# A change to a kernel

A Trainium2 kernel in Tile for eight cores. Each change is traced through the code before it is run; then its result is given, and at the end why.

## The inputs

From the reference program:

~~~python
kernel_name = 'mk_seq_postln_d1_jaxref_r8_398a40'
~~~

The reference program's inputs, by name, type and shape, before any split over the cores:

~~~text
L0_attn_x: bfloat16 [2, 1024, 128]
L0_attn_wq: bfloat16 [128, 128]
L0_attn_wk: bfloat16 [128, 128]
L0_attn_wv: bfloat16 [128, 128]
L0_attn_wgq: bfloat16 [128, 64]
L0_attn_wgk: bfloat16 [128, 64]
L0_attn_wgv: bfloat16 [128, 64]
L0_attn_r_out_w: bfloat16 [64, 128]
L0_attn_gate_local_w: bfloat16 [16, 8]
L0_attn_gate_remote_w: bfloat16 [16, 8]
L0_attn_w_out: bfloat16 [128, 128]
L0_ffn_w1_w: bfloat16 [512, 128]
L0_ffn_w1_s: bfloat16 [512]
L0_ffn_w2_w: bfloat16 [512, 128]
L0_ffn_w2_s: bfloat16 [512]
L0_ffn_h1_w: bfloat16 [512, 512]
L0_ffn_h1_s: bfloat16 [512]
L0_ffn_h2_w: bfloat16 [512, 512]
L0_ffn_h2_s: bfloat16 [512]
L0_ffn_w3_w: bfloat16 [128, 512]
L0_ffn_w3_s: bfloat16 [128]
~~~

## The kernel

This version passes the check below.

~~~python
import numpy as np
import ml_dtypes
from concourse import bass, mybir
from concourse.replica_groups import get_cc_xor_peer_info
BF = mybir.dt.bfloat16
F32 = mybir.dt.float32
ACT = mybir.ActivationFunctionType
OP = mybir.AluOpType
NEG = -1.0e30
EPS = 1e-5
SC = 1.0 / float(np.sqrt(8.0))
def input_shard_spec():
    return {"L0_attn_x": ("core_a", None, None)}
def _tables():
    p = np.arange(128)
    a = {}
    a["ident"] = np.eye(128, dtype=np.float32)
    key = (p % 32)[:, None]
    q = np.arange(32)[None, :]
    prev = np.where(key > q, 0.0, NEG)
    own = np.where(key <= q, 0.0, NEG)
    pat = np.concatenate([prev, own], 1)
    first = np.concatenate([np.full_like(prev, NEG), own], 1)
    a["mask"] = np.concatenate([first, pat], 1)
    a["hm"] = (((p // 8) % 4)[:, None] == np.arange(4)[None, :]).astype(np.float32)
    a["hm8"] = ((p // 8)[:, None] == np.arange(8)[None, :]) / 16.0
    lat = np.zeros((16, 4, 128), np.float32)
    for c in range(4):
        for g in range(16):
            lat[g, c, :] = np.where((p % 64) > 16 * c + g, NEG, 0.0)
    a["lat"] = lat.reshape(16, 512)
    qg = np.zeros((16, 256), np.float32)
    for g in range(16):
        qg[g, 16 * g : 16 * g + 16] = 1.0
    a["qg"] = qg
    d = np.arange(128)
    a["vm"] = (((d // 8) % 4)[None, :] == (p // 32)[:, None]).astype(np.float32)
    a["bd"] = ((d // 8)[None, :] == (p // 8)[:, None]).astype(np.float32)
    d64 = np.arange(64)
    gv = np.zeros((128, 4, 64), np.float32)
    for hp in range(4):
        gv[:, hp, :] = (d64 // 8)[None, :] == (2 * hp + p // 64)[:, None]
    a["gv"] = gv.reshape(128, 256) / 16.0
    def pack(names):
        off, o, cols = {}, 0, []
        for n in names:
            w = a[n].shape[1]
            off[n] = (o, w)
            o += w
            cols.append(a[n])
        return np.ascontiguousarray(np.concatenate(cols, 1)).astype(ml_dtypes.bfloat16), off
    return pack(["ident", "mask", "hm", "hm8"]), pack(["vm", "bd", "gv"]), pack(["lat"]), qg.astype(ml_dtypes.bfloat16)
def kernel(tc, ins, outs):
    nc = tc.nc
    out = outs[0]
    ET = mybir.EngineType
    i_ = {k.replace("L0_attn_", "").replace("L0_ffn_", ""): v[tuple([slice(None)] * len(v.shape))] for k, v in ins.items()}
    x = i_["x"]
    (ca_np, ca_off), (cb_np, cb_off), (cl_np, cl_off), qg_np = _tables()
    ca_dram = nc.inline_tensor(ca_np, name="const_a")
    cb_dram = nc.inline_tensor(cb_np, name="const_b")
    cl_dram = nc.inline_tensor(cl_np, name="const_l")
    qg_dram = nc.inline_tensor(qg_np, name="const_q")
    WA, WB = ca_np.shape[1], cb_np.shape[1]
    with tc.manual_schedule(), tc.sbuf_pool(name="sb", bufs=1) as sb, tc.psum_pool(name="ps", bufs=1) as ps:
        tiles = {}
        def T(name, shape, dt=BF):
            if name not in tiles:
                tiles[name] = sb.tile(shape, dt, name=name)
            return tiles[name]
        bank = [ps.tile([128, 512], F32, name=f"bank{k}") for k in range(8)]
        every = T("every", [128, 7, 256])
        xall = T("xall", [128, 1056])
        xT = T("xT", [128, 288])
        cl = T("cl", [80, 512])
        gqT = T("gqT", [80, 256])
        gkx = T("gkx", [80, 4, 2, 64])
        ca = T("ca", [128, WA])
        cb = T("cb", [128, WB])
        wq, wk, wv = (T(n, [128, 128]) for n in ("wq", "wk", "wv"))
        wgq, wgk, wgv = (T(n, [128, 64]) for n in ("wgq", "wgk", "wgv"))
        r_out = T("r_out", [64, 128])
        w_out = T("w_out", [128, 128])
        gcol = T("gcol", [128, 2, 1])
        w1T, w2T = (T(n, [128, 1, 512]) for n in ("w1T", "w2T"))
        h1T, h2T = (T(n, [128, 4, 512]) for n in ("h1T", "h2T"))
        w3T = T("w3T", [128, 4, 128])
        s_bf = T("s_bf", [128, 4, 4])
        s3 = T("s3", [128, 128])
        warm = T("warm", [128, 512])
        Vm = T("Vm", [128, 9, 128])
        eps = T("eps", [128, 1], F32)
        tiny = T("tiny", [128, 1], F32)
        nc.sync.dma_start(out=ca[:], in_=ca_dram[:, :])
        nc.sync.dma_start_transpose(out=xall[:, 32:1056].rearrange("p (o t) -> p o t", o=1), in_=x[0])
        nc.gpsimd.dma_start(out=wk[:], in_=i_["wk"])
        nc.gpsimd.dma_start(out=wq[:], in_=i_["wq"])
        nc.gpsimd.dma_start(out=wgq[:], in_=i_["wgq"])
        nc.vector.memset(warm[:], 0.0)
        nc.scalar.preload_act_table_set("natural_log_exp_and_others")
        nc.scalar.activation(out=tiny[:], in_=warm[:, 0:1], func=ACT.Exp)
        nc.sync.dma_start(out=wv[:], in_=i_["wv"])
        nc.scalar.dma_start(out=cb[:], in_=cb_dram[:, :])
        nc.scalar.dma_start(out=wgk[:], in_=i_["wgk"])
        nc.scalar.dma_start(out=wgv[:], in_=i_["wgv"])
        nc.sync.dma_start(out=cl[64:80, :], in_=cl_dram[:, :])
        nc.scalar.dma_start(out=gqT[64:80, :], in_=qg_dram[:, :])
        with nc.allow_non_contiguous_dma(reason="per-partition scalars"):
            for k, n in enumerate(["gate_local_w", "gate_remote_w"]):
                nc.gpsimd.dma_start(out=gcol[:, k, :], in_=i_[n].rearrange("h (d o) -> (h d) o", o=1))
        nc.sync.dma_start_transpose(out=w1T[:], in_=i_["w1_w"])
        nc.sync.dma_start_transpose(out=w2T[:], in_=i_["w2_w"])
        nc.sync.dma_start_transpose(out=h1T[:], in_=i_["h1_w"])
        nc.sync.dma_start_transpose(out=h2T[:], in_=i_["h2_w"])
        nc.sync.dma_start_transpose(out=w3T[:], in_=i_["w3_w"])
        def A(n):
            o, w = ca_off[n]
            return ca[:, o : o + w]
        def B(n):
            o, w = cb_off[n]
            return cb[:, o : o + w]
        ident = A("ident")
        vmask = B("vm")
        gvmask = B("gv").rearrange("p (h d) -> p h d", d=64)
        def mm(o, lhsT, rhs, start=False, stop=True, **kw):
            nc.tensor.matmul(o, lhsT=lhsT, rhs=rhs, start=start, stop=stop, skip_group_check=True, **kw)
        def spin(b, n, w=512):
            for _ in range(n):
                mm(bank[b][:, 512 - w : 512], warm[:, 0:128], warm[:, 0:w], start=True)
        c_dve = nc.vector.partition_id() % 4
        nc.vector.memset(xall[:, 0:32], 0.0)
        nc.vector.memset(Vm[:], 0.0)
        nc.vector.memset(eps[:], EPS)
        nc.vector.memset(every[:], 0.0)
        chk = T("chk", [128, 512], F32)
        nc.vector.memset(chk[64:128, 256:512], 0.0)
        hm = T("hm", [128, 4], F32)
        mask0 = T("mask0", [128, 64])
        gcf = T("gcf", [128, 2], F32)
        wgb = T("wgb", [128, 2, 128])
        s_f = T("s_f", [128, 4, 4], F32)
        w3s = T("w3s", [128, 4, 128])
        gcat = T("gcat", [128, 4, 128])
        pooled = T("pooled", [128, 2, 64])
        tree = xall[:, 32:1056].rearrange("p (n j) -> p n j", j=16)
        for w in (8, 4, 2):
            nxt = T(f"tree{w}", [128, 64, w], F32)
            nc.gpsimd.tensor_tensor(out=nxt[:], in0=tree[:, :, 0:w], in1=tree[:, :, w : 2 * w], op=OP.add)
            tree = nxt
        nc.gpsimd.tensor_tensor(
            out=pooled[:], in0=tree[:, :, 0].unsqueeze(1).to_broadcast([128, 2, 64]),
            in1=tree[:, :, 1].unsqueeze(1).to_broadcast([128, 2, 64]), op=OP.add,
        )
        nc.gpsimd.tensor_copy(out=gcf[:], in_=gcol[:, :, 0])
        for k in range(2):
            nc.gpsimd.tensor_scalar(out=wgb[:, k, :], in0=B("bd"), scalar1=gcf[:, k : k + 1], scalar2=None, op0=OP.mult)
        nc.gpsimd.tensor_scalar(out=gcat[:, :, 64:128], in0=gvmask, scalar1=16.0, scalar2=None, op0=OP.mult)
        nc.gpsimd.dma_start(out=r_out[:], in_=i_["r_out_w"])
        nc.gpsimd.dma_start(out=w_out[:], in_=i_["w_out"])
        with nc.allow_non_contiguous_dma(reason="per-partition scales"):
            for k, n in enumerate(["w1_s", "w2_s", "h1_s", "h2_s"]):
                nc.gpsimd.dma_start(out=s_bf[:, k, :], in_=i_[n].rearrange("(c p) -> p c", p=128))
        nc.gpsimd.dma_start(out=s3[:], in_=i_["w3_s"].rearrange("(o d) -> o d", o=1).to_broadcast([128, 128]))
        nc.gpsimd.tensor_copy(out=s_f[:], in_=s_bf[:])
        for k in range(4):
            nc.gpsimd.tensor_tensor(out=w3s[:, k, :], in0=w3T[:, k, :], in1=s3[:], op=OP.mult)
        nc.vector.tensor_copy(out=xT[:], in_=xall[:, bass.ds(c_dve * 256, 288)])
        nc.vector.tensor_copy(out=hm[:], in_=A("hm"))
        o0, _ = ca_off["mask"]
        nc.vector.tensor_copy(out=mask0[:], in_=ca[:, bass.ds((c_dve + 3) // 4 * 64 + o0, 64)])
        xo = xT[:, 32:288]
        spin(7, 4)
        Qp, Kp, GQp = bank[7][:, 0:256], bank[4:6], bank[7][0:64, 256:512]
        S = bank[0:4]
        def mask_init(r):
            mm(
                S[r][:, 64:512].rearrange("p (b w) -> p b w", w=64), ident,
                A("mask")[:, 64:128].unsqueeze(1).to_broadcast([128, 7, 64]), start=True, stop=False,
            )
        def score(r):
            for kb in range(-1, 8):
                lo = max(0, 64 * kb + 32)
                hi = min(512, 64 * kb + 96)
                q0, q1 = max(0, 32 * kb), min(256, 32 * kb + 64)
                mm(S[r][:, lo:hi], Km[32 * r : 32 * r + 32, kb + 1, :, :], qT[32 * r : 32 * r + 32, q0:q1])
        for r in range(4):
            mask_init(r)
        for k in range(2):
            mm(Kp[k][:, 0:288], wk[:], xT[:], start=True)
        mm(Qp, wq[:], xo, start=True)
        mm(GQp, wgq[:], xo)
        for r in range(4):
            mm(S[r][:, 0:64], ident, mask0[:], stop=False)
        Km = T("Km", [128, 9, 4, 32])
        qT = T("qT", [128, 256])
        kv = [k[:, 0:288].rearrange("p (b w) -> p b w", w=32) for k in Kp]
        km = []
        for h in range(2):
            km.append(nc.scalar.activation(out=Km[:, :, h, :], in_=kv[0], func=ACT.Copy, scale=hm[:, h : h + 1]))
        for h in range(2, 4):
            k = nc.vector.tensor_scalar(out=Km[:, :, h, :], in0=kv[1], scalar1=hm[:, h : h + 1], scalar2=None, op0=OP.mult)
            for o in km[:2]:
                tc.declare_no_dep(k.ins, o.ins, reason="disjoint head columns of Km")
        nc.scalar.activation(out=qT[:], in_=Qp, func=ACT.Copy)
        nc.scalar.activation(out=gqT[0:64, :], in_=GQp, func=ACT.Copy)
        PG = bank[4]
        Vb = [PG[:, 192:480], bank[6][:, 0:288]]
        wvv = wv[:].rearrange("p (r h d) -> p r h d", r=4, h=4)
        for heads in ((1, 2, 3), (0,)):
            for kb in range(9):
                for h in heads:
                    mm(
                        Vb[min(h, 1)][32 * h : 32 * h + 32, 32 * kb : 32 * kb + 32].rearrange("p (r d) -> p r d", d=8),
                        xT[:, 32 * kb : 32 * kb + 32], wvv[:, :, h, :], start=True, tile_position=(0, 32 * h),
                    )
        vc = []
        for h in range(4):
            p0 = 32 * h
            dst = Vm[p0 : p0 + 32].rearrange("p k (r c) -> p (k r) c", c=32)[:, :, 8 * h : 8 * h + 8]
            src = Vb[min(h, 1)][p0 : p0 + 32].rearrange("p (k d) -> p k d", d=8)
            if h < 1:
                vc.append(nc.scalar.activation(out=dst, in_=src, func=ACT.Copy))
            else:
                v = nc.vector.tensor_copy(out=dst, in_=src)
                for o in vc:
                    tc.declare_no_dep(v.ins, o.ins, reason="different partitions of Vm")
        nc.vector.tensor_copy(
            out=gkx[64:80].rearrange("p h a n -> p h (a n)"),
            in_=cl[64:80, bass.ds(c_dve * 128, 128)].unsqueeze(1).to_broadcast([16, 4, 128]),
        )
        PT = [T(f"PT{r}", [128, 512]) for r in range(4)]
        PR = [T(f"PR{g}", [128, 2, 256]) for g in range(2)]
        ez = T("ez", [128, 512], F32)
        for r in range(3):
            score(r)
        mm(PG[:, 128:192], pooled[:].rearrange("p a n -> p (a n)"), wgv[:], start=True)
        mm(PG[0:64, 64:128], wgk[:], pooled[:, 0, :])
        score(3)
        nc.vector.tensor_tensor(
            out=gkx[0:64].rearrange("p h a n -> p (h a) n"), in0=PG[0:64, 64:128].unsqueeze(1).to_broadcast([64, 8, 64]),
            in1=A("hm8")[0:64, :].unsqueeze(2).to_broadcast([64, 8, 64]), op=OP.mult,
        )
        nc.vector.tensor_tensor(
            out=gcat[:, :, 0:64], in0=PG[:, 128:192].unsqueeze(1).to_broadcast([128, 4, 64]), in1=gvmask, op=OP.mult,
        )
        onesbd = vmask[:, 0:32]
        OD = bank[6]
        def attend(r):
            P = PT[r]
            o = OD[32 * r : 32 * r + 32, 0:256]
            dn = OD[32 * r : 32 * r + 32, 256:512]
            for kb in (0, 2, 4, 6, -1, 1, 3, 5, 7):
                lo = max(0, 64 * kb + 32)
                hi = min(512, 64 * kb + 96)
                q0, q1 = max(0, 32 * kb), min(256, 32 * kb + 64)
                mm(o[:, q0:q1], Vm[:, kb + 1, 32 * r : 32 * r + 32], P[:, lo:hi], start=(kb == 0), stop=(kb % 2 != 0), tile_position=(0, 32 * r))
            Pv = P[:].rearrange("p (b w) -> p b w", w=64)
            dv = dn.rearrange("p (b w) -> p b w", w=32)
            mm(dv, onesbd, Pv[:, :, 32:64], stop=False, tile_position=(0, 32 * r))
            mm(dv, onesbd, Pv[:, :, 0:32], tile_position=(0, 32 * r))
        for r in range(4):
            nc.scalar.activation(out=PT[r][:], in_=S[r][:], func=ACT.Exp, scale=SC)
        Zp = bank[7]
        attend(0)
        for k in range(2):
            mm(Zp[:, 256 * k : 256 * k + 256], wgb[:, k, :], qT[:], start=(k == 0))
        nc.scalar.activation(out=ez[:], in_=Zp[:], func=ACT.Exp, scale=-1.0)
        Sr = bank[0:2]
        def remote_scores():
            for hp in range(4):
                g, pp = hp // 2, hp % 2
                mm(Sr[g][:, 256 * pp : 256 * pp + 256], gkx[:, hp].rearrange("p a n -> p (a n)"), gqT[:], start=(pp == 0))
        remote_scores()
        for g in range(2):
            nc.scalar.activation(out=PR[g][:].rearrange("p a q -> p (a q)"), in_=Sr[g][:], func=ACT.Exp, scale=SC)
        attend(1)
        nc.vector.tensor_scalar(out=ez[:], in0=ez[:], scalar1=1.0e18, scalar2=1.0, op0=OP.min, op1=OP.add)
        attend(2)
        attend(3)
        RD = bank[5]
        def remote_sums():
            for hp in range(4):
                mm(RD[:, 0:256], gcat[:, hp, :], PR[hp // 2][:, hp % 2, :], start=(hp == 0), stop=(hp == 3))
        remote_sums()
        def layernorm(src, nm, dt):
            st = T("st" + nm, [128, 2, 6], F32)
            mv = T("mv" + nm, [128, 2, 2], F32)
            rs = T("rs" + nm, [128, 2], F32)
            ys = T("ys" + nm, [128, 2, 128], dt)
            for t in range(2):
                nc.vector.bn_stats(out=st[:, t, :], in_=src[t])
            for t in range(2):
                nc.vector.bn_aggr(out=mv[:, t, :], in_=st[:, t, :])
            nc.scalar.activation(out=rs[:], in_=mv[:, :, 1], func=ACT.Ln, bias=eps[:])
            nc.scalar.activation(out=rs[:], in_=rs[:], func=ACT.Exp, scale=-0.5)
            for t in range(2):
                nc.vector.tensor_scalar(
                    out=ys[:, t, :], in0=src[t],
                    scalar1=mv[:, t, 0:1], scalar2=None, op0=OP.subtract,
                )
            return ys, rs
        def dense_gelu(src, wT, k, nm, banks, last=False):
            dst = [T(f"{nm}{c}", [128, 256]) for c in range(4)]
            order = [(c, j) for j in range(4) for c in range(3)] + [(3, j) for j in range(4)]
            for c, j in order:
                mm(bank[banks + c][:, 0:256], wT[:, j, 128 * c : 128 * c + 128], src[j][:], start=(j == 0), stop=(j == 3))
            for c in range(4):
                w = 128 if last and c == 3 else 256
                for o in range(0, 256, w):
                    nc.scalar.activation(out=dst[c][:, o : o + w], in_=bank[banks + c][:, o : o + w], func=ACT.Gelu, scale=s_f[:, k, c : c + 1])
            return dst
        okm = T("okm", [128, 1])
        onecol = T("onecol", [128, 1])
        flag = T("flag", [1, 1], mybir.dt.int32)
        nc.vector.memset(onecol[:], 1.0)
        def guard_flag():
            sq = T("sq", [128, 512], F32)
            ok = T("ok", [128, 512])
            nc.vector.tensor_tensor(out=sq[:], in0=chk[:], in1=chk[:], op=OP.mult)
            nc.vector.tensor_scalar(out=ok[:], in0=sq[:], scalar1=1600.0, scalar2=None, op0=OP.is_le)
            nc.vector.tensor_reduce(out=okm[:], in_=ok[:], axis=mybir.AxisListType.X, op=OP.min)
        def finish_attention(spins):
            lz = T("lz", [128, 512], F32)
            ld = T("ld", [128, 256], F32)
            lnd, lnr = chk[:, 0:256], chk[0:64, 256:512]
            lr = T("lr", [64, 256], F32)
            nc.scalar.activation(out=lz[:], in_=ez[:], func=ACT.Ln)
            nc.scalar.activation(out=lnd, in_=OD[:, 256:512], func=ACT.Ln)
            nc.scalar.activation(out=lnr, in_=RD[64:128, 0:256], func=ACT.Ln)
            nc.vector.tensor_tensor(out=ld[:], in0=lnd, in1=lz[:, 0:256], op=OP.add)
            nc.scalar.activation(out=lr[:], in_=lnr, func=ACT.Exp, scale=-1.0)
            nc.scalar.activation(out=lz[:, 256:512], in_=lz[:, 256:512], func=ACT.Exp, scale=-1.0)
            nc.scalar.activation(out=ld[:], in_=ld[:], func=ACT.Exp, scale=-1.0)
            rem = T("rem", [64, 256])
            nc.vector.tensor_tensor(out=rem[:], in0=lr[:], in1=RD[0:64, 0:256], op=OP.mult)
            if spins:
                spin(1, 5)
            Rp = bank[4][:, 0:256]
            mm(Rp, r_out[:], rem[:], start=True)
            re_ = T("re_", [128, 256])
            lo_ = T("lo_", [128, 256])
            nc.vector.tensor_tensor(out=lo_[:], in0=ld[:], in1=OD[:, 0:256], op=OP.mult)
            nc.vector.tensor_tensor(out=re_[:], in0=lz[:, 256:512], in1=Rp, op=OP.mult)
            xq = xo.rearrange("p (q t) -> p t q", t=2)
            lov = lo_[:].rearrange("p (q t) -> p t q", t=2)
            rev = re_[:].rearrange("p (q t) -> p t q", t=2)
            Yp = [bank[3][:, 0:128], bank[2][:, 0:128]]
            for t in range(2):
                mm(Yp[t], xq[:, t, :], ident, start=True, stop=False)
            for t in range(2):
                mm(Yp[t], lov[:, t, :], w_out[:], stop=False)
            for t in range(2):
                mm(Yp[t], rev[:, t, :], w_out[:])
            if spins:
                spin(0, 5)
            ysa, rsa = layernorm(Yp, "a", BF)
            dg = [T(f"dg{t}", [128, 128]) for t in range(2)]
            nc.scalar.preload_act_table_set("silu_and_others")
            for t in range(2):
                nc.vector.tensor_scalar(out=dg[t][:], in0=ident, scalar1=rsa[:, t : t + 1], scalar2=None, op0=OP.mult)
            x1T = T("x1T", [128, 256])
            for t in range(2):
                mm(bank[6 + t][:, 0:128], ysa[:, t, :], dg[t][:], start=True)
            for t in range(2):
                nc.vector.tensor_copy(out=x1T[:, 128 * t : 128 * t + 128], in_=bank[6 + t][:, 0:128])
            return x1T
        def feed_forward(x1T, check):
            hA = [T(f"hA{c}", [128, 256]) for c in range(4)]
            for c in range(4):
                mm(bank[c][:, 0:256], w1T[:, 0, 128 * c : 128 * c + 128], x1T[:], start=True)
                mm(bank[c + 4][:, 0:256], w2T[:, 0, 128 * c : 128 * c + 128], x1T[:], start=True)
                sg = T(f"sg{c}", [128, 256], F32)
                nc.scalar.activation(out=sg[:], in_=bank[c][:, 0:256], func=ACT.Silu, scale=s_f[:, 0, c : c + 1])
                nc.vector.scalar_tensor_tensor(out=hA[c][:], in0=bank[c + 4][:, 0:256], scalar=s_f[:, 1, c : c + 1], in1=sg[:], op0=OP.mult, op1=OP.mult)
            if check:
                guard_flag()
            nc.scalar.preload_act_table_set("gelu_and_others")
            hB = dense_gelu(hA, h1T, 2, "hB", 0)
            hC = dense_gelu(hB, h2T, 3, "hC", 4, last=True)
            nc.scalar.preload_act_table_set("natural_log_exp_and_others")
            if check:
                mm(bank[3][0:1, 256:257], okm[:], onecol[:], start=True)
                nc.vector.tensor_scalar(out=flag[:], in0=bank[3][0:1, 256:257], scalar1=127.5, scalar2=None, op0=OP.is_lt)
            Fp = [bank[0][:, 0:128], bank[1][:, 0:128]]
            for t in range(2):
                mm(Fp[t], x1T[:, 128 * t : 128 * t + 128], ident, start=True, stop=False)
            for j in range(4):
                for t in range(2):
                    mm(Fp[t], hC[j][:, 128 * t : 128 * t + 128], w3s[:, j, :], stop=(j == 3))
            ysb, rsb = layernorm(Fp, "b", F32)
            mine = T("mine", [128, 2, 128])
            f1 = nc.scalar.activation(out=mine[:, 1, :], in_=ysb[:, 1, :], func=ACT.Copy, scale=rsb[:, 1:2])
            nc.vector.tensor_scalar(out=mine[:, 0, :], in0=ysb[:, 0, :], scalar1=rsb[:, 0:1], scalar2=None, op0=OP.mult)
            return mine
        def remax():
            for r in range(4):
                mask_init(r)
                mm(S[r][:, 0:64], ident, mask0[:], stop=False)
                score(r)
            for r in range(4):
                nc.scalar.activation(out=sx[:], in_=S[r][:], func=ACT.Copy)
                nc.vector.transpose(out=st_[:], in_=sx[:])
                v = st_[:].rearrange("p (b w) -> p b w", w=64)
                nc.vector.tensor_reduce(out=mx[:, 0:8], in_=v, axis=mybir.AxisListType.X, op=OP.max)
                nc.vector.tensor_tensor(out=v, in0=v, in1=mx[:, 0:8].unsqueeze(2).to_broadcast([128, 8, 64]), op=OP.subtract)
                nc.vector.transpose(out=sx[:], in_=st_[:])
                nc.scalar.activation(out=PT[r][:], in_=sx[:], func=ACT.Exp, scale=SC)
            remote_scores()
            for g in range(2):
                nc.scalar.activation(out=sx[:], in_=Sr[g][:], func=ACT.Copy)
                nc.vector.transpose(out=st_[:], in_=sx[:])
                v = st_[:].rearrange("p (b w) -> p b w", w=32)
                nc.vector.tensor_reduce(out=mx[:], in_=v, axis=mybir.AxisListType.X, op=OP.max)
                for k in range(4):
                    o = 32 * (k ^ 1)
                    nc.vector.tensor_copy(out=my[32 * k : 32 * k + 32, :], in_=mx[o : o + 32, :])
                nc.vector.tensor_tensor(out=mx[:], in0=mx[:], in1=my[:], op=OP.max)
                nc.vector.tensor_tensor(out=v, in0=v, in1=mx[:].unsqueeze(2).to_broadcast([128, 16, 32]), op=OP.subtract)
                nc.vector.transpose(out=sx[:], in_=st_[:])
                nc.scalar.activation(out=PR[g][:].rearrange("p a q -> p (a q)"), in_=sx[:], func=ACT.Exp, scale=SC)
            for r in range(4):
                attend(r)
            remote_sums()
        sx = T("sx", [128, 512], F32)
        st_ = T("st_", [128, 512], F32)
        mx = T("mx", [128, 16], F32)
        my = T("my", [128, 16], F32)
        x1T = finish_attention(True)
        with tc.collective(replica_groups=[list(range(8))], shared_outs=[every[:]], sems=3) as cc:
            recv = cc.sems
            groups = ((1, 2, 3), (4, 5, 6), (7,))
            mine = feed_forward(x1T, True)
            fl = nc.values_load(flag[0:1, 0:1], min_val=0, max_val=1)
            with tc.If(fl > 0):
                remax()
                feed_forward(finish_attention(False), False)
            m2 = mine[:].rearrange("p t d -> p (t d)")
            for arm in tc.SwitchCoreId([ET.Pool]):
                r = arm.logical % 8
                if r:
                    to = get_cc_xor_peer_info(arm.logical, r, node_id_4=arm.node_id_4)
                    cc.remote_dma(every[:, r - 1, :], m2, remote_sem=recv[(r - 1) // 3], pid=to.peer_pid, routing_id=to.peer_routing_id, dma_engine_mask=to.peer_dma_mask)
                else:
                    cc.wait_entry_barrier(synchronizes=[])
                    for g, ks in enumerate(groups):
                        n = sum(get_cc_xor_peer_info(arm.logical + k, k, node_id_4=arm.node_id_4).peer_dma_mask.bit_count() for k in ks)
                        cc.wait_inc(recv[g], n, acquire=[every[:, ks[0] - 1 : ks[-1], :]])
        ov = out[:, :, :].rearrange("b (s p t) d -> p (b s) (t d)", p=128, t=2)
        nc.scalar.dma_start(out=ov[:, 0, :], in_=m2)
        for g, ks in enumerate(groups):
            q = nc.scalar if g == 1 else nc.sync
            q.dma_start(out=ov[:, ks[0] : ks[-1] + 1, :], in_=every[:, ks[0] - 1 : ks[-1], :])
~~~

## The check

Each version is built for the chip and then run in the instruction-level simulator with its race detector on. The run must end, and the outputs must be finite and agree with the reference within bounds. A version can fail by a data race, a semaphore race, a deadlock, NaN or inf, wrong values, a read of memory that it has not written, or a refusal by the build. The simulator fills memory that was never written with NaN and refuses most reads of bytes that still belong to an earlier tile. Tile gives a tile its slot at its first write; tiles of one tag take their slots in the order in which the code first writes them, while other ready work may be reordered; a deadlock over slots is found when the kernel is built.

## Change 1, to the kernel above

~~~diff
--- before.py
+++ after.py
@@ -89,8 +89,8 @@
         s3 = T("s3", [128, 128])
         warm = T("warm", [128, 512])
         Vm = T("Vm", [128, 9, 128])
-        eps = T("eps", [128, 1], F32)
         tiny = T("tiny", [128, 1], F32)
+        first = T("first", [128, 1], F32)
         nc.sync.dma_start(out=ca[:], in_=ca_dram[:, :])
         nc.sync.dma_start_transpose(out=xall[:, 32:1056].rearrange("p (o t) -> p o t", o=1), in_=x[0])
         nc.gpsimd.dma_start(out=wk[:], in_=i_["wk"])
@@ -98,7 +98,7 @@
         nc.gpsimd.dma_start(out=wgq[:], in_=i_["wgq"])
         nc.vector.memset(warm[:], 0.0)
         nc.scalar.preload_act_table_set("natural_log_exp_and_others")
-        nc.scalar.activation(out=tiny[:], in_=warm[:, 0:1], func=ACT.Exp)
+        nc.scalar.activation(out=first[:], in_=warm[:, 0:1], func=ACT.Exp)
         nc.sync.dma_start(out=wv[:], in_=i_["wv"])
         nc.scalar.dma_start(out=cb[:], in_=cb_dram[:, :])
         nc.scalar.dma_start(out=wgk[:], in_=i_["wgk"])
@@ -113,6 +113,10 @@
         nc.sync.dma_start_transpose(out=h1T[:], in_=i_["h1_w"])
         nc.sync.dma_start_transpose(out=h2T[:], in_=i_["h2_w"])
         nc.sync.dma_start_transpose(out=w3T[:], in_=i_["w3_w"])
+        with nc.allow_non_contiguous_dma(reason="per-partition scales"):
+            for k, n in enumerate(["w1_s", "w2_s", "h1_s", "h2_s"]):
+                nc.sync.dma_start(out=s_bf[:, k, :], in_=i_[n].rearrange("(c p) -> p c", p=128))
+        nc.sync.dma_start(out=s3[:], in_=i_["w3_s"].rearrange("(o d) -> o d", o=1).to_broadcast([128, 128]))
         def A(n):
             o, w = ca_off[n]
             return ca[:, o : o + w]
@@ -130,11 +134,15 @@
         c_dve = nc.vector.partition_id() % 4
         nc.vector.memset(xall[:, 0:32], 0.0)
         nc.vector.memset(Vm[:], 0.0)
-        nc.vector.memset(eps[:], EPS)
+        nc.vector.memset(tiny[:], 1.0e-30)
+        cpow = T("cpow", [128, 2, 2], F32)
+        nc.vector.memset(cpow[:, 0, :], -0.5)
+        nc.vector.memset(cpow[:, 1, :], -1.0)
         nc.vector.memset(every[:], 0.0)
         chk = T("chk", [128, 512], F32)
         nc.vector.memset(chk[64:128, 256:512], 0.0)
         hm = T("hm", [128, 4], F32)
+        hmb = A("hm")
         mask0 = T("mask0", [128, 64])
         gcf = T("gcf", [128, 2], F32)
         wgb = T("wgb", [128, 2, 128])
@@ -151,26 +159,16 @@
             out=pooled[:], in0=tree[:, :, 0].unsqueeze(1).to_broadcast([128, 2, 64]),
             in1=tree[:, :, 1].unsqueeze(1).to_broadcast([128, 2, 64]), op=OP.add,
         )
-        nc.gpsimd.tensor_copy(out=gcf[:], in_=gcol[:, :, 0])
-        for k in range(2):
-            nc.gpsimd.tensor_scalar(out=wgb[:, k, :], in0=B("bd"), scalar1=gcf[:, k : k + 1], scalar2=None, op0=OP.mult)
         nc.gpsimd.tensor_scalar(out=gcat[:, :, 64:128], in0=gvmask, scalar1=16.0, scalar2=None, op0=OP.mult)
         nc.gpsimd.dma_start(out=r_out[:], in_=i_["r_out_w"])
         nc.gpsimd.dma_start(out=w_out[:], in_=i_["w_out"])
-        with nc.allow_non_contiguous_dma(reason="per-partition scales"):
-            for k, n in enumerate(["w1_s", "w2_s", "h1_s", "h2_s"]):
-                nc.gpsimd.dma_start(out=s_bf[:, k, :], in_=i_[n].rearrange("(c p) -> p c", p=128))
-        nc.gpsimd.dma_start(out=s3[:], in_=i_["w3_s"].rearrange("(o d) -> o d", o=1).to_broadcast([128, 128]))
-        nc.gpsimd.tensor_copy(out=s_f[:], in_=s_bf[:])
-        for k in range(4):
-            nc.gpsimd.tensor_tensor(out=w3s[:, k, :], in0=w3T[:, k, :], in1=s3[:], op=OP.mult)
         nc.vector.tensor_copy(out=xT[:], in_=xall[:, bass.ds(c_dve * 256, 288)])
         nc.vector.tensor_copy(out=hm[:], in_=A("hm"))
         o0, _ = ca_off["mask"]
         nc.vector.tensor_copy(out=mask0[:], in_=ca[:, bass.ds((c_dve + 3) // 4 * 64 + o0, 64)])
         xo = xT[:, 32:288]
         spin(7, 4)
-        Qp, Kp, GQp = bank[7][:, 0:256], bank[4:6], bank[7][0:64, 256:512]
+        Qp, Kp, GQp = bank[7][:, 0:256], bank[5][:, 0:288], bank[7][0:64, 256:512]
         S = bank[0:4]
         def mask_init(r):
             mm(
@@ -185,24 +183,31 @@
                 mm(S[r][:, lo:hi], Km[32 * r : 32 * r + 32, kb + 1, :, :], qT[32 * r : 32 * r + 32, q0:q1])
         for r in range(4):
             mask_init(r)
-        for k in range(2):
-            mm(Kp[k][:, 0:288], wk[:], xT[:], start=True)
+        mm(Kp, wk[:], xT[:], start=True)
         mm(Qp, wq[:], xo, start=True)
         mm(GQp, wgq[:], xo)
         for r in range(4):
             mm(S[r][:, 0:64], ident, mask0[:], stop=False)
+        Kb = T("Kb", [128, 9, 32])
         Km = T("Km", [128, 9, 4, 32])
         qT = T("qT", [128, 256])
-        kv = [k[:, 0:288].rearrange("p (b w) -> p b w", w=32) for k in Kp]
-        km = []
-        for h in range(2):
-            km.append(nc.scalar.activation(out=Km[:, :, h, :], in_=kv[0], func=ACT.Copy, scale=hm[:, h : h + 1]))
-        for h in range(2, 4):
-            k = nc.vector.tensor_scalar(out=Km[:, :, h, :], in0=kv[1], scalar1=hm[:, h : h + 1], scalar2=None, op0=OP.mult)
-            for o in km[:2]:
-                tc.declare_no_dep(k.ins, o.ins, reason="disjoint head columns of Km")
+        big = T("big", [128, 4], F32)
+        prod = T("prod", [128, 2])
+        shift = T("shift", [128, 6], F32)
         nc.scalar.activation(out=qT[:], in_=Qp, func=ACT.Copy)
         nc.scalar.activation(out=gqT[0:64, :], in_=GQp, func=ACT.Copy)
+        nc.vector.tensor_scalar(
+            out=Kb[:].rearrange("p b w -> p (b w)"), in0=Kp, scalar1=1.0, scalar2=0.0, op0=OP.mult, op1=OP.abs_max, accum_out=big[:, 0:1],
+        )
+        for h in range(4):
+            nc.vector.tensor_scalar(out=Km[:, :, h, :], in0=Kb[:], scalar1=hm[:, h : h + 1], scalar2=None, op0=OP.mult)
+        def bound(k, n, q, o):
+            nc.vector.tensor_reduce(out=big[0:n, o + 1 : o + 2], in_=q, axis=mybir.AxisListType.X, op=OP.max, apply_absolute_value=True)
+            nc.vector.scalar_tensor_tensor(out=prod[0:n, k : k + 1], in0=big[0:n, o : o + 1], scalar=-SC, in1=big[0:n, o + 1 : o + 2], op0=OP.mult, op1=OP.mult)
+        def shifts(dst, src):
+            nc.vector.tensor_scalar(out=dst, in0=src, scalar1=70.0, scalar2=0.0, op0=OP.add, op1=OP.min)
+        BS = bank[5]
+        bound(0, 128, qT[:], 0)
         PG = bank[4]
         Vb = [PG[:, 192:480], bank[6][:, 0:288]]
         wvv = wv[:].rearrange("p (r h d) -> p r h d", r=4, h=4)
@@ -213,17 +218,11 @@
                         Vb[min(h, 1)][32 * h : 32 * h + 32, 32 * kb : 32 * kb + 32].rearrange("p (r d) -> p r d", d=8),
                         xT[:, 32 * kb : 32 * kb + 32], wvv[:, :, h, :], start=True, tile_position=(0, 32 * h),
                     )
-        vc = []
-        for h in range(4):
+        for h in (1, 2, 3, 0):
             p0 = 32 * h
             dst = Vm[p0 : p0 + 32].rearrange("p k (r c) -> p (k r) c", c=32)[:, :, 8 * h : 8 * h + 8]
             src = Vb[min(h, 1)][p0 : p0 + 32].rearrange("p (k d) -> p k d", d=8)
-            if h < 1:
-                vc.append(nc.scalar.activation(out=dst, in_=src, func=ACT.Copy))
-            else:
-                v = nc.vector.tensor_copy(out=dst, in_=src)
-                for o in vc:
-                    tc.declare_no_dep(v.ins, o.ins, reason="different partitions of Vm")
+            nc.scalar.activation(out=dst, in_=src, func=ACT.Copy)
         nc.vector.tensor_copy(
             out=gkx[64:80].rearrange("p h a n -> p h (a n)"),
             in_=cl[64:80, bass.ds(c_dve * 128, 128)].unsqueeze(1).to_broadcast([16, 4, 128]),
@@ -231,6 +230,15 @@
         PT = [T(f"PT{r}", [128, 512]) for r in range(4)]
         PR = [T(f"PR{g}", [128, 2, 256]) for g in range(2)]
         ez = T("ez", [128, 512], F32)
+        for r in range(4):
+            mm(
+                BS[:, 288 + r : 289 + r], hmb[32 * r : 32 * r + 32].unsqueeze(2).to_broadcast([32, 4, 32]), prod[32 * r : 32 * r + 32, 0:1],
+                start=(r == 0), tile_position=(32 * r, 0),
+            )
+        shifts(shift[:, 0:4], BS[:, 288:292])
+        nc.vector.tensor_copy(out=gcf[:], in_=gcol[:, :, 0])
+        for k in range(2):
+            nc.vector.tensor_scalar(out=wgb[:, k, :], in0=B("bd"), scalar1=gcf[:, k : k + 1], scalar2=None, op0=OP.mult)
         for r in range(3):
             score(r)
         mm(PG[:, 128:192], pooled[:].rearrange("p a n -> p (a n)"), wgv[:], start=True)
@@ -243,6 +251,22 @@
         nc.vector.tensor_tensor(
             out=gcat[:, :, 0:64], in0=PG[:, 128:192].unsqueeze(1).to_broadcast([128, 4, 64]), in1=gvmask, op=OP.mult,
         )
+        nc.vector.tensor_reduce(out=big[0:64, 2:3], in_=PG[0:64, 64:128], axis=mybir.AxisListType.X, op=OP.max, apply_absolute_value=True)
+        bound(1, 64, gqT[0:64, :], 2)
+        Zp = bank[7]
+        zc = T("zc", [128, 512], F32)
+        for k in range(2):
+            mm(Zp[:, 256 * k : 256 * k + 256], wgb[:, k, :], qT[:], start=(k == 0))
+        nc.vector.tensor_scalar(out=zc[:], in0=Zp[:], scalar1=-80.0, scalar2=None, op0=OP.max)
+        for g in range(2):
+            for pp in range(2):
+                h = 4 * g + 2 * pp
+                mm(
+                    BS[:, 292 + g : 293 + g], A("hm8")[0:64, h : h + 2].unsqueeze(2).to_broadcast([64, 2, 64]), prod[0:64, 1:2],
+                    start=(g + pp == 0),
+                )
+        nc.vector.tensor_scalar(out=shift[:, 4:6], in0=BS[:, 292:294], scalar1=16.0, scalar2=70.0, op0=OP.mult, op1=OP.add)
+        nc.vector.tensor_scalar(out=shift[:, 4:6], in0=shift[:, 4:6], scalar1=0.0, scalar2=None, op0=OP.min)
         onesbd = vmask[:, 0:32]
         OD = bank[6]
         def attend(r):
@@ -259,12 +283,15 @@
             mm(dv, onesbd, Pv[:, :, 32:64], stop=False, tile_position=(0, 32 * r))
             mm(dv, onesbd, Pv[:, :, 0:32], tile_position=(0, 32 * r))
         for r in range(4):
-            nc.scalar.activation(out=PT[r][:], in_=S[r][:], func=ACT.Exp, scale=SC)
-        Zp = bank[7]
+            nc.scalar.activation(out=PT[r][:], in_=S[r][:], func=ACT.Exp, scale=SC, bias=shift[:, r : r + 1])
+        gate = T("gate", [128, 512], F32)
+        nc.scalar.activation(out=ez[:], in_=zc[:], func=ACT.Exp, scale=-1.0)
+        nc.gpsimd.tensor_scalar(out=ez[:], in0=ez[:], scalar1=1.0, scalar2=None, op0=OP.add)
+        nc.gpsimd.tensor_tensor(out=gate[:], in0=ez[:], in1=cpow[:, 1, 0:1].to_broadcast([128, 512]), op=OP.pow)
+        nc.gpsimd.tensor_copy(out=s_f[:], in_=s_bf[:])
+        for k in range(4):
+            nc.gpsimd.tensor_tensor(out=w3s[:, k, :], in0=w3T[:, k, :], in1=s3[:], op=OP.mult)
         attend(0)
-        for k in range(2):
-            mm(Zp[:, 256 * k : 256 * k + 256], wgb[:, k, :], qT[:], start=(k == 0))
-        nc.scalar.activation(out=ez[:], in_=Zp[:], func=ACT.Exp, scale=-1.0)
         Sr = bank[0:2]
         def remote_scores():
             for hp in range(4):
@@ -272,9 +299,8 @@
                 mm(Sr[g][:, 256 * pp : 256 * pp + 256], gkx[:, hp].rearrange("p a n -> p (a n)"), gqT[:], start=(pp == 0))
         remote_scores()
         for g in range(2):
-            nc.scalar.activation(out=PR[g][:].rearrange("p a q -> p (a q)"), in_=Sr[g][:], func=ACT.Exp, scale=SC)
+            nc.scalar.activation(out=PR[g][:].rearrange("p a q -> p (a q)"), in_=Sr[g][:], func=ACT.Exp, scale=SC, bias=shift[:, 4 + g : 5 + g])
         attend(1)
-        nc.vector.tensor_scalar(out=ez[:], in0=ez[:], scalar1=1.0e18, scalar2=1.0, op0=OP.min, op1=OP.add)
         attend(2)
         attend(3)
         RD = bank[5]
@@ -291,8 +317,8 @@
                 nc.vector.bn_stats(out=st[:, t, :], in_=src[t])
             for t in range(2):
                 nc.vector.bn_aggr(out=mv[:, t, :], in_=st[:, t, :])
-            nc.scalar.activation(out=rs[:], in_=mv[:, :, 1], func=ACT.Ln, bias=eps[:])
-            nc.scalar.activation(out=rs[:], in_=rs[:], func=ACT.Exp, scale=-0.5)
+            nc.gpsimd.tensor_scalar(out=rs[:], in0=mv[:, :, 1], scalar1=EPS, scalar2=None, op0=OP.add)
+            nc.gpsimd.tensor_tensor(out=rs[:], in0=rs[:], in1=cpow[:, 0, :], op=OP.pow)
             for t in range(2):
                 nc.vector.tensor_scalar(
                     out=ys[:, t, :], in0=src[t],
@@ -320,27 +346,25 @@
             nc.vector.tensor_scalar(out=ok[:], in0=sq[:], scalar1=1600.0, scalar2=None, op0=OP.is_le)
             nc.vector.tensor_reduce(out=okm[:], in_=ok[:], axis=mybir.AxisListType.X, op=OP.min)
         def finish_attention(spins):
-            lz = T("lz", [128, 512], F32)
             ld = T("ld", [128, 256], F32)
+            lr = T("lr", [64, 256], F32)
+            go = T("go", [128, 256], F32)
+            rem = T("rem", [64, 256])
+            re_ = T("re_", [128, 256])
+            lo_ = T("lo_", [128, 256])
             lnd, lnr = chk[:, 0:256], chk[0:64, 256:512]
-            lr = T("lr", [64, 256], F32)
-            nc.scalar.activation(out=lz[:], in_=ez[:], func=ACT.Ln)
-            nc.scalar.activation(out=lnd, in_=OD[:, 256:512], func=ACT.Ln)
-            nc.scalar.activation(out=lnr, in_=RD[64:128, 0:256], func=ACT.Ln)
-            nc.vector.tensor_tensor(out=ld[:], in0=lnd, in1=lz[:, 0:256], op=OP.add)
+            nc.scalar.activation(out=lnd, in_=OD[:, 256:512], func=ACT.Ln, bias=tiny[:])
+            nc.scalar.activation(out=lnr, in_=RD[64:128, 0:256], func=ACT.Ln, bias=tiny[64:128])
+            nc.vector.tensor_tensor(out=go[:], in0=gate[:, 0:256], in1=OD[:, 0:256], op=OP.mult)
             nc.scalar.activation(out=lr[:], in_=lnr, func=ACT.Exp, scale=-1.0)
-            nc.scalar.activation(out=lz[:, 256:512], in_=lz[:, 256:512], func=ACT.Exp, scale=-1.0)
-            nc.scalar.activation(out=ld[:], in_=ld[:], func=ACT.Exp, scale=-1.0)
-            rem = T("rem", [64, 256])
+            nc.scalar.activation(out=ld[:], in_=lnd, func=ACT.Exp, scale=-1.0)
             nc.vector.tensor_tensor(out=rem[:], in0=lr[:], in1=RD[0:64, 0:256], op=OP.mult)
             if spins:
                 spin(1, 5)
             Rp = bank[4][:, 0:256]
             mm(Rp, r_out[:], rem[:], start=True)
-            re_ = T("re_", [128, 256])
-            lo_ = T("lo_", [128, 256])
-            nc.vector.tensor_tensor(out=lo_[:], in0=ld[:], in1=OD[:, 0:256], op=OP.mult)
-            nc.vector.tensor_tensor(out=re_[:], in0=lz[:, 256:512], in1=Rp, op=OP.mult)
+            nc.vector.tensor_tensor(out=lo_[:], in0=ld[:], in1=go[:], op=OP.mult)
+            nc.vector.tensor_tensor(out=re_[:], in0=gate[:, 256:512], in1=Rp, op=OP.mult)
             xq = xo.rearrange("p (q t) -> p t q", t=2)
             lov = lo_[:].rearrange("p (q t) -> p t q", t=2)
             rev = re_[:].rearrange("p (q t) -> p t q", t=2)
@@ -377,7 +401,6 @@
             nc.scalar.preload_act_table_set("gelu_and_others")
             hB = dense_gelu(hA, h1T, 2, "hB", 0)
             hC = dense_gelu(hB, h2T, 3, "hC", 4, last=True)
-            nc.scalar.preload_act_table_set("natural_log_exp_and_others")
             if check:
                 mm(bank[3][0:1, 256:257], okm[:], onecol[:], start=True)
                 nc.vector.tensor_scalar(out=flag[:], in0=bank[3][0:1, 256:257], scalar1=127.5, scalar2=None, op0=OP.is_lt)
@@ -393,6 +416,7 @@
             nc.vector.tensor_scalar(out=mine[:, 0, :], in0=ysb[:, 0, :], scalar1=rsb[:, 0:1], scalar2=None, op0=OP.mult)
             return mine
         def remax():
+            nc.scalar.preload_act_table_set("natural_log_exp_and_others")
             for r in range(4):
                 mask_init(r)
                 mm(S[r][:, 0:64], ident, mask0[:], stop=False)
~~~

### Trace

1. The diff, in order.
- `eps` goes. `first` takes the warm-up Exp, and `tiny` is memset to 1e-30.
- The loads of `s_bf` and `s3` move from the GpSimd queue to sync.
- `cpow` [128,2,2] holds -0.5 and -1.0. `hmb` is the bf16 mask inside `ca`.
- `gcf`/`wgb` move to VectorE. `s_f`/`w3s` move later on GpSimd.
- K is projected once, into bank 5 columns 0:288, and copied to `Kb` with `accum_out=big[:, 0:1]`. All four heads of `Km` come from VectorE.
- `bound`, `shifts`, `prod`, `shift` and `BS = bank[5]` are new.
- The `Vm` copies all go to ScalarE.
- Four row-tiled matmuls write `BS[:, 288+r]`. Four more write `BS[:, 292+g]`.
- `Zp` moves earlier and is clamped into `zc`. `gate` is a pow on GpSimd.
- The Exp calls gain `bias=shift`.
- Layernorm's rsqrt becomes add and pow on GpSimd.
- `finish_attention` uses `gate` and `go`. One table preload moves into `remax`.

2. Warm-up and constants. Is `tiny` written before the Ln bias reads it? `nc.vector.memset(tiny[:], 1.0e-30)` covers all 128 partitions, and `tiny[64:128]` is a subset. `cpow[:, 0, :]` and `cpow[:, 1, :]` are both filled before GpSimd reads them. No reader of `eps` remains. Closed.

3. Scales. `s_bf` is loaded for k = 0..3 on sync and read by `nc.gpsimd.tensor_copy(out=s_f[:], in_=s_bf[:])`. `s3` and `w3T` are read after that. The tiles carry these dependencies, so Tile emits the waits. `s_f` is first used in the feed-forward, which is later in program order.

4. K copy. `Kp` is [128,288] fp32, 1152 bytes of the 2 KiB bank. `Kb` has 9*32 = 288 elements, so the shapes match. Could `op1=OP.abs_max` with 0.0 make `Kb` equal |K|? With `accum_out` present, op1 may instead be the reduction and 0.0 its seed. The Trainium skill does not say, and the printed lines do not decide it. The bound's use of `big[:, 0:1]` as max|K| fits the reduction reading. This remains a residual doubt and carries no finding.

5. `bound(0, 128, qT[:], 0)` writes `big[:,1:2]` = max|q|, then `prod[:,0:1]` = -SC*maxK*maxq. `prod` column 0 covers all 128 partitions before the matmuls read it. `bound(1, 64, ..., 2)` reads `big[0:64,2:3]`, written one line earlier, and fills `big[0:64,3:4]` and `prod[0:64,1:2]`. Every byte read was written.

6. The four local-bound matmuls: `BS[:, 288 + r : 289 + r]`, `start=(r == 0), tile_position=(32 * r, 0)`.
- r=0: lhsT is partitions 0:32, [32,4,32], so 128 output columns. rhs is [32,1]. The output is bank 5 column 288 on 128 partitions. first_mm clears the bits of bank 5 in all four quadrants.
- r=1: rows 32:64, tile (32,0), column 289, bits clear, so it should overwrite.
- r=3: rows 96:128, tile (96,0), column 291.
The `has_written` arithmetic is sound if the four run one after another.

7. Do they run one after another? They are adjacent on TensorE with nothing between them, and they sit on four distinct row groups. The Trainium skill's TensorE page has matmuls on different row groups overlap with starts about 4 ns apart, starting and ending in program order. That order does not keep their writes apart. The PSUM page states that different row tiles may not access the same bank at the same time, that software must keep them apart, and that such writes into one bank and quadrant were measured to collide, with silently wrong sums at one or two columns. Here each has one column, and all four touch bank 5 in all four quadrants.

8. Does some dependency separate them? All four read `prod`, so they become ready together after `bound`. Their outputs lie in one tile, `bank[5]`, but two TensorE instructions get queue order only, and queue order does not cover different row tiles. No line in the loop touches another engine between r and r+1.

9. Comparison with the older row-tiled code: `score(r)` uses rows 32r and writes `S[r]`, so row tile r owns bank r. `attend(r)` uses `tile_position=(0, 32 * r)`: column tiles on separate quadrants. The V projection has column tiles too. The `mask_init` matmuls into `S[r]` span all 128 rows, so they share row groups with the scores. The new loop is thus the first place where disjoint row tiles write one bank. The suspicion of step 7 stands.

10. Remote bound: lhsT is `A("hm8")[0:64, h:h+2]`, K=64, from partition 0 each time, so all four share row groups. g=0,pp=0 starts column 292, and pp=1 adds. g=1 finds column 293 clear, overwrites, then adds. Columns 288..291 lose bits, not data. The factor 16 undoes hm8's 1/16. Sound.

11. Shift meaning. PT partitions are (h, key), and the shift is constant within a head, so it cancels against the denominator. Remote shifts are per (g, a), shared by both pp, and cancel the same way. Values are min(0, 70 - bound). An underflow gives ln(1e-30) = -69, whose square exceeds 1600, and sets the flag.

12. Engine legality. GpSimd reads `ez`, `mv`, `rs` and `cpow`, all SBUF. `go` takes one PSUM input, `OD`. `rem` and `re_` do too. GpSimd pow support is not stated by the Trainium skill.

13. Order and deadlock. PE's bound matmuls wait for VectorE's `bound`, which waits for ScalarE's `qT`, which waits for `Qp`, issued earlier. `zc` waits for `Zp`, which waits for `wgb`, earlier on VectorE. The `Vm` copies precede the Exps. No cycle appears. `RD = bank[5]` is written after the `shift` reads by tile dependency.

14. Tables. The last Copy activations need no exp set, since copy is in every set. `remax` reloads the log/exp set before its Exps. Closed.

15. Weighing. The four row-tiled writes into bank 5 have no wait between them, and they come early, before the Exps into `PT`. The race detector is likely to meet that PSUM conflict first. The `abs_max` form and the pow on GpSimd are lesser doubts. The forecast is a data race of the bank-conflict kind.

Verdict before the run: it fails with a data race (chance of passing: 32 in 100).

### Result

The version was refused by the build.

~~~text
AssertionError: matmul: the stationary operand (lhsT) lowers to [[268, 32], [1, 4], [0, 32]], which must be a [K, M] pattern with exactly one free dimension (got 3 dims including the partition dim); slice or rearrange lhsT so its free dims merge (the compiler back end: "RHS AP can only have one free dimension")
~~~

## Trying a fix

The build refuses a matmul's stationary operand: `[[268, 32], [1, 4], [0, 32]]` is 32 partitions of `ca` (row of 268 columns), then 4 mask columns, then a zero-step repeat of 32. Steps 1 and 0 cannot merge into one free dimension. The new local-bound line broadcasting `hmb` set it off; the new remote line broadcasting `A("hm8")` to `[64, 2, 64]` has the same form. A repair can supply stored, contiguous expansions, since the broadcast is legal as VectorE input. Slicing each quadrant again would keep the hazard of steps 7 and 8: four row tiles writing bank 5. So the local bounds become one K=128 matmul whose four moving columns are `prod` masked by p // 32, a mask that `vmask` holds at every eighth column.

~~~diff
--- before.py
+++ after.py
@@ -165,4 +165,8 @@
         nc.vector.tensor_copy(out=xT[:], in_=xall[:, bass.ds(c_dve * 256, 288)])
         nc.vector.tensor_copy(out=hm[:], in_=A("hm"))
+        hmx = T("hmx", [128, 4, 32])
+        nc.vector.tensor_copy(out=hmx[:], in_=hmb.unsqueeze(2).to_broadcast([128, 4, 32]))
+        hm8x = T("hm8x", [64, 8, 64])
+        nc.vector.tensor_copy(out=hm8x[:], in_=A("hm8")[0:64, :].unsqueeze(2).to_broadcast([64, 8, 64]))
         o0, _ = ca_off["mask"]
         nc.vector.tensor_copy(out=mask0[:], in_=ca[:, bass.ds((c_dve + 3) // 4 * 64 + o0, 64)])
@@ -209,4 +213,9 @@
         BS = bank[5]
         bound(0, 128, qT[:], 0)
+        prodr = T("prodr", [128, 4])
+        nc.vector.tensor_tensor(
+            out=prodr[:], in0=vmask[:, 0:32].rearrange("p (r e) -> p r e", e=8)[:, :, 0],
+            in1=prod[:, 0:1].to_broadcast([128, 4]), op=OP.mult,
+        )
         PG = bank[4]
         Vb = [PG[:, 192:480], bank[6][:, 0:288]]
@@ -231,9 +240,5 @@
         PR = [T(f"PR{g}", [128, 2, 256]) for g in range(2)]
         ez = T("ez", [128, 512], F32)
-        for r in range(4):
-            mm(
-                BS[:, 288 + r : 289 + r], hmb[32 * r : 32 * r + 32].unsqueeze(2).to_broadcast([32, 4, 32]), prod[32 * r : 32 * r + 32, 0:1],
-                start=(r == 0), tile_position=(32 * r, 0),
-            )
+        mm(BS[:, 288:292], hmx[:].rearrange("p h w -> p (h w)"), prodr[:], start=True)
         shifts(shift[:, 0:4], BS[:, 288:292])
         nc.vector.tensor_copy(out=gcf[:], in_=gcol[:, :, 0])
@@ -263,5 +268,5 @@
                 h = 4 * g + 2 * pp
                 mm(
-                    BS[:, 292 + g : 293 + g], A("hm8")[0:64, h : h + 2].unsqueeze(2).to_broadcast([64, 2, 64]), prod[0:64, 1:2],
+                    BS[:, 292 + g : 293 + g], hm8x[:, h : h + 2, :].rearrange("p a n -> p (a n)"), prod[0:64, 1:2],
                     start=(g + pp == 0),
                 )
~~~

Both stationary operands become one contiguous run of 128 columns, and the single local matmul sums the same eight products per head and r, with no row tiles left in bank 5. The new tiles add 256, 1024 and 8 bytes per partition before padding, which is little. The remaining risks were hidden by the refusal: the meaning of `abs_max` with `accum_out`, `pow` on GpSimd, and the accuracy of the shifted Exps. They keep the estimate moderate. Chance of passing: 69 in 100.

The patched version stopped with an error in the simulator.

~~~text
concourse.bass_interp.WorkerFailure: Worker process crashed during simulation: 1 (exit code 1), 2 (exit code 1), 3 (exit code 1), 4 (exit code 1), 5 (exit code 1), 6 (exit code 1), 7 (exit code 1), 8 (exit code 1)
Worker 1 raised NotImplementedError: DVE TensorScalarPtr wait:S[PE_88]>=9 out=[dt.bfloat16@Kb_215_set:[[288, 128], [1, 288]], dt.float32@big_218_set:[[4, 128], [1, 1]]] in=[dt.float32@bank5_107_set:[[512, 128], [1, 288]], 1, 0] op0=AluOpType.mult reverse0=False op1=AluOpType.abs_max reverse1=False apply_transpose=False is_tensor_scalar_addr=False is_scalar_tensor_tensor=False is_tensor_tensor_scan=False negate_second_output=False  update:S[DVE_88]++1 layer=timed_kernel: abs_max has no VectorE implementation on trn2 (neuron-cc rejects it); use GpSimd
(The other workers' errors are in this exception's `raised`, and on stderr.)
~~~

### A second try, on top of the first

The first fault is gone: the build lowered `hmx` and `hm8x`, and the simulator now stops on another that the refusal hid. The message names VectorE's TensorScalarPtr from `bank5` [1, 288] into `Kb` with `big` as its second output and says that `abs_max` has no VectorE implementation on trn2. That is the new K copy with `op1=OP.abs_max` and `accum_out=big[:, 0:1]`. Its suggestion of GpSimd cannot serve here, since `Kp` lies in PSUM, which GpSimd cannot access. A repair must give a signed bf16 `Kb` and max|K| in `big[:, 0:1]`. A VectorE copy, then the `tensor_reduce` with `apply_absolute_value=True` that `bound` already uses, supplies both, still from one K projection. No other printed line uses `abs_max`.

~~~diff
--- before.py
+++ after.py
@@ -201,6 +201,7 @@
         nc.scalar.activation(out=qT[:], in_=Qp, func=ACT.Copy)
         nc.scalar.activation(out=gqT[0:64, :], in_=GQp, func=ACT.Copy)
-        nc.vector.tensor_scalar(
-            out=Kb[:].rearrange("p b w -> p (b w)"), in0=Kp, scalar1=1.0, scalar2=0.0, op0=OP.mult, op1=OP.abs_max, accum_out=big[:, 0:1],
+        nc.vector.tensor_copy(out=Kb[:].rearrange("p b w -> p (b w)"), in_=Kp)
+        nc.vector.tensor_reduce(
+            out=big[:, 0:1], in_=Kb[:].rearrange("p b w -> p (b w)"), axis=mybir.AxisListType.X, op=OP.max, apply_absolute_value=True,
         )
         for h in range(4):
~~~

The copy keeps the sign of K whatever the accumulate form would have done, and the reduction fills `big[:, 0:1]` before `bound` reads it. Tile orders both on the tiles, and no new space is needed. The simulator has not yet reached the absolute-value reductions or the GpSimd `pow`, so either may be refused in turn, and the values after the shifts are still unproved. The rest of the chain reads only written bytes. Chance of passing: 75 in 100.

The patched version passed the check.

The run confirms that stored expansions build and that a copy plus an absolute-value reduction gives usable values; the patched version was not run on a chip. No run tested the single local matmul alone. The patch cures the fault, giving up the fused accumulation and the four row tiles. The remote shift's `scalar1=16.0` could be mended: `gkx` keeps the 1/16.

## Why change 1 failed

The rule comes from the build: outside the DoubleRow modes, a stationary operand may have one free dimension only, once the free dims that can merge have merged. Two dims of nonzero step merge when the outer step equals the inner count times the inner step; for the local bound 1 is not 32 × 0, and for the remote bound 1 is not 64 × 0.

Before the change, `Km[32 * r : 32 * r + 32, kb + 1, :, :]` also had shape [32, 4, 32], but with steps 32 and 1, so it merged into 128 columns.

The second rule comes from the simulator: `abs_max` is not available to VectorE on trn2. The earlier kernel was safe from it because its VectorE copies of K used only `op0=OP.mult`, with no second operation.

On a chip. The build refuses this version, so no program exists and nothing reaches a chip.

The trace in hindsight. Step 6 wrote "lhsT is partitions 0:32, [32,4,32], so 128 output columns". It counted elements and did not write out the steps. Step 10 called the remote matmuls "Sound" in the same way. Its remark that 16 undoes the 1/16 of `hm8` also missed that `gkx` carries that 1/16, so the remote bound is 16 times looser than needed; the shift still cancels.

Step 4 asked what `abs_max` with `accum_out` computes, but not whether VectorE has the operation, and step 12 left it out of the legality review.

Steps 7 to 9 argued a bank conflict among four row tiles in bank 5. That rests on the PSUM page's rule, but no run tested it: the build ended first, and the patched version has one matmul over all 128 rows instead. Step 15 expected the race detector to object first, although each version is built before it is simulated.

To carry over. When a change gives a matmul a broadcast or reshaped `lhsT`, write its [step, count] list and check that the free dims merge into one. A step of 0 inside a nonzero step does not merge, even when the element count is right. For each new ALU operation, check separately that its engine has it.
